# A change to a kernel

A Trainium2 kernel in raw Bass. Each change is traced through the code before it is run; then its result is given, and at the end why.

## The inputs

From the reference program:

~~~python
kernel_name = 'mk_conv_preact_d4_conv_nchw64_r2_cbf0e9'
~~~

The reference program's inputs, by name, type and shape:

~~~text
x: float32 [16, 32, 64, 64]
L0_conv_weight: float32 [32, 32, 6, 6]
L0_conv_bias: float32 [32]
L1_conv_offset_w: float32 [18, 32, 3, 3]
L1_conv_offset_b: float32 [18]
L1_conv_prelu_a: float32 [1]
L1_conv_dconv_w: float32 [32, 4, 3, 3]
L1_conv_dconv_b: float32 [32]
L2_conv_conv_w: float32 [4, 32, 32, 3, 3]
L2_conv_ds_w: float32 [32, 32, 1, 1]
L2_conv_bn_gamma: float32 [5, 32]
L2_conv_bn_beta: float32 [5, 32]
L2_conv_bn_mean: float32 [5, 32]
L2_conv_bn_var: float32 [5, 32]
L3_conv_W_conv: float32 [32, 32, 3, 3]
L3_conv_b_conv: float32 [32]
L3_conv_W_edge: float32 [32, 32]
L3_conv_W_att1: float32 [4, 32]
L3_conv_b_att1: float32 [4]
L3_conv_W_att2: float32 [32, 4]
L3_conv_b_att2: float32 [32]
~~~

## The kernel

This version passes the check below. Parts that the changes do not touch are left out, as marked.

~~~python
from contextlib import ExitStack
import concourse.bass as bass
from concourse import mybir
F32 = mybir.dt.float32
BF16 = mybir.dt.bfloat16
I32 = mybir.dt.int32
ALU = mybir.AluOpType
ACT = mybir.ActivationFunctionType
AX = mybir.AxisListType
N, C, H, W = 16, 32, 64, 64
STRIPS = 4
P = STRIPS * C
RS = H // STRIPS
PIX = RS * W
HALF = PIX // 2
PR = RS + 2
TAPS = 9
CORNERS = 4
FREQ = 6
TR, TC = RS // 4, W // 4
NT = TR * TC
SUB = PIX // 128
Q = STRIPS * SUB
OFFC = 2 * TAPS
PARTS = 8
JB = Q // PARTS
IDX = 4
RING = 2 * JB
PATCH = CORNERS * C
CONVS = 4
DT = 3
GTAPS = TAPS - DT
CHUNKS = (GTAPS + 3) // 4
SLOTS = PARTS * DT
DSEL = DT * Q
ITEMS = DT * PARTS
XW = W + 1
XL = PR * XW + 2
XG = (H + 2) * XW
SHIFTS = 3
TAPC = SHIFTS * C
GW = 11
WIN = GW + 1
PAIRS = 3
WQ = 4
WT = WIN // WQ
ROWS = 2 * PAIRS + WIN
EPS = 1e-5
RELU_SCALE = 10.0 / 255.0
HT_SCALE = 10.0 / 127.0
MIN_SCALE = 2e-16
THETA = 0.7
ROUND = 12582912.0
BLOCKS = -(-(H * XW + W) // P)
TROWS = BLOCKS * P
PATCHES = [range(8 * i, min(8 * i + 8, BLOCKS)) for i in range(-(-BLOCKS // 8))]
NPATCH = len(PATCHES)
S_DVE = ["moments0", "spread0", "norm0"]
S_PE = ["mean0", "var0"]
S_ACT = ["std0"]
A_DVE = ["freqs", "inverse", "x1", "moments1", "spread1", "norm1", "offsets_read", "index", "selectors", "columns", "weights"]
A_PE = ([f"freq{a}" for a in range(FREQ)] + ["mean1", "var1", "offconva", "offconvb", "offsets"]
        + [f"patch{j}" for j in range(NPATCH)] + ["coords"])
A_ACT = ([f"freq{a}" for a in range(FREQ)] + ["conv", "std1", "offconva", "offconvb"]
         + [f"patch{j}" for j in range(NPATCH)] + ["coords", "hats"])
C_DVE = ["moments2", "spread2", "norm2", "relu0", "down", "relu1", "relu2", "x3", "moments3", "spread3", "norm3", "edges",
         "out"]
C_PE = ["mean2", "var2", "conv0a", "conv0b", "downa", "downb", "conv1a", "conv1b", "conv2a", "conv2b", "conv3a",
        "conv3b", "mean3", "var3", "edgea", "edgeb", "squeeze", "excite"]
LAST_READ = {8: "downb", 11: "conv1b", 14: "conv2b", 17: "conv3b", 23: "excite"}
C_ACT = ["std2", "conv0a", "conv0b", "downa", "downb", "conv1a", "conv1b", "conv2a", "conv2b", "conv3a", "conv3b",
         "std3", "edgea", "edgeb", "squeeze", "excite"]
V_BIAS0, V_BIASD, V_GAMMA, V_BETA, V_MEAN, V_VAR, V_BIAS3, V_ATT2 = 0, 1, 2, 7, 12, 17, 22, 23
NVEC = 24
def chunk_start(k):
    return min(4 * k, GTAPS - 4)
def dense_tap(e):
    return DT - 1 - e
def block_at(g, j):
    return j * PARTS + g
def live(n):
    return not isinstance(n, int) or 0 <= n < N
def live_s(n):
    return not isinstance(n, int) or 0 <= n <= N
def known_zero(n):
    return isinstance(n, int) and n == 0
class Events:
    def __init__(self, sem, names):
        self.sem, self.names = sem, names
    def at(self, n, name):
        return n * len(self.names) + self.names.index(name) + 1
class Chain:
    def __init__(self, eng, sem):
        self.eng, self.sem, self.n = eng, sem, 0
    def add(self, ins):
        self.n += 1
        ins.then_inc(self.sem, 1)
        return self.n
    def upto(self, n):
        self.eng.wait_ge(self.sem, n)
    def join(self):
        self.eng.wait_ge(self.sem, self.n)
    def step(self, ins):
        self.add(ins)
        self.join()
    def restart(self):
        if self.n:
            self.join()
            self.eng.sem_clear(self.sem)
            self.n = 0
def schedule(eng, chain, slot, prepare=None):
    def period(n):
        for s in range(SLOTS):
            slot(n, s)
# ... lines 115 to 127 left out
def build(nc, x, w0, w1off, w1d, w2t, w2n, wds, w3t, w3e, watt1, watt2, vecs, off_bias, prelu_a, batt1, out):
    with ExitStack() as ctx:
        def sb(name, shape, dt=F32):
            return ctx.enter_context(nc.sbuf_tensor(name, shape, dt))
        def psum(name, shape):
            return ctx.enter_context(nc.psum_tensor(name, shape, F32))
        def sem(name):
            return ctx.enter_context(nc.semaphore(name))
        table = nc.dram_tensor("patch_table", [2 * TROWS, PATCH], F32).ap()
        coord_table = nc.dram_tensor("coord_table", [1 + 2 * ITEMS, ROWS * HALF], F32).ap()[1:, :]
        plane_act = nc.dram_tensor("plane_act", [C, XG + 2], BF16)
# ... lines 139 to 154 left out
        w_dense = sb("w_dense", [P, DT, 8, 4])
# ... lines 156 to 181 left out
        col_hat = [sb(f"col_hat{b}", [P, WT, HALF]) for b in range(3)]
# ... lines 183 to 199 left out
        ps_a = psum("ps_a", [P, 2, HALF])
        ps_y = psum("ps_y", [P, P])
        ps_w = psum("ps_w", [P, HALF])
        ps_r = psum("ps_r", [P, 2, HALF])
# ... lines 204 to 224 left out
        planes_cleared = sem("planes_cleared")
        plane_out = sem("plane_out")
        taps_a_in = sem("taps_a_in")
        taps_c_in = sem("taps_c_in")
        taps_act_in = sem("taps_act_in")
        bank_free = sem("bank_free")
        table_cleared = sem("table_cleared")
        table_out = sem("table_out")
        out_stored = sem("out_stored")
        image_in = sem("image_in")
        coords_out = sem("coords_out")
        row_in_in = [sem(f"row_in_in{b}") for b in range(2)]
        col_hat_in = [sem(f"col_hat_in{b}") for b in range(3)]
        gathered = [sem(f"gathered{j}") for j in range(RING)]
        idx_placed = sem("idx_placed")
        weighted = sem("weighted")
        image_ready = sem("image_ready")
        row_in_read = sem("row_in_read")
        select_made = sem("select_made")
        rows_made = sem("rows_made")
        tile_weighed = sem("tile_weighed")
        dense_folded = sem("dense_folded")
        turned = sem("turned")
        copied = sem("copied")
        folded = sem("folded")
        conv_saved = sem("conv_saved")
        x2_ready = sem("x2_ready")
        t_flat, v_flat = wino[:, 0], wino[:, 1]
        wino_t = t_flat.rearrange("p (a b) -> p a b", a=FREQ)
        wino_v = v_flat.rearrange("p (a r b c) -> p a r b c", a=FREQ, r=TR, b=FREQ)
        wino_m = v_flat.rearrange("p (a x) -> p a x", a=FREQ)
        c_flat = wino_c[:].rearrange("p r b c -> p (r b c)")
        wino_y = c_flat[:, 0:16 * NT].rearrange("p (w r t) -> p w r t", w=4, r=4)
        taps_a = wino[:].rearrange("p a b -> p (a b)")[0:TAPC, 0:XG]
        off_rows = c_flat[:, 0:PIX]
        assert 6 * Q * TAPS == PR * FREQ * TC
        off, off_t, cell = (c_flat[:, i * 2 * Q * TAPS:(i + 1) * 2 * Q * TAPS].rearrange("p (d q k) -> p d q k", d=2, k=TAPS)
                            for i in range(3))
        hat = t_flat[:, 4 * Q * TAPS:].rearrange("p (u d q k) -> p u d q k", u=2, d=2, k=TAPS)
        turned_in = t_flat[0:DSEL, 0:3 * P].rearrange("p (d s) -> p d s", d=3)
        sel_next = t_flat[:, 3 * P:3 * P + 3 * DSEL].rearrange("p (d s) -> p d s", d=3)
        assert ROWS * P == FREQ * TR * FREQ * TC and 3 * (P + DSEL) <= 4 * Q * TAPS
        coords_t = v_flat.rearrange("p (r s) -> p r s", s=P)[0:DSEL]
        image_next = t_flat[:, 0:PAIRS * WIN * C]
        lower = ps_w[:, 0:GTAPS * 2 * C].rearrange("p (k f) -> p k f", f=2 * C)
        w_part = ps_w[:, GTAPS * 2 * C:GTAPS * 2 * C + JB * GTAPS * CORNERS].rearrange("p (j k m) -> p j k m", j=JB, k=GTAPS)
        zeros = values[:, 0, 0, 0:4].rearrange("p k c -> p (k c)")
        def strip_rows(t):
            return t[:, 1:1 + PR * XW].rearrange("p (r w) -> p r w", w=XW)
        rows_a, rows_c = strip_rows(xn_a), strip_rows(xn_c)
        inner_a, inner_c, inner_act = (strip_rows(t)[:, 1:RS + 1, 0:W] for t in (xn_a, xn_c, act_c))
        def tap_rows(t):
            return t.rearrange("p (r w) -> p r w", w=XW)
        taps_c_rows = tap_rows(taps_c[:])
        taps_act = taps_c[:].bitcast(BF16)[:, 0:XG]
        def rows(t):
            return t.rearrange("p (r w) -> p r w", w=W)
# ... lines 282 to 284 left out
        def raw_part(n):
            nonlocal o
            o += n
            return raw[:, o - n:o]
# ... lines 289 to 300 left out
        def copies(dst, src, ks):
            for k in ks:
                dx, s = divmod(k, STRIPS)
                lo = 1 + XW + s * RS * XW if s > 0 else dx
                hi = 1 + XW + (s + 1) * RS * XW if s < STRIPS - 1 else dx + XG
                yield dst[dx * C:(dx + 1) * C, lo - dx:hi - dx], src[s * C:(s + 1) * C, lo - s * RS * XW:hi - s * RS * XW]
        def first_image(n):
            return known_zero(n)
        def last_image(n):
            return isinstance(n, int) and n == N - 1
        n_weight_dmas = 0
        block = ctx.enter_context(nc.Block())
        @block.sync
        def _(sp):
# ... lines 315 to 318 left out
            def load_x(n):
                for s in range(STRIPS):
                    sp.dma_start(x0[s * C:(s + 1) * C, :],
                                 x[bass.ds(n, 1), :, s * RS:(s + 1) * RS, :].rearrange("n c r w -> (n c) (r w)")
                                 ).then_inc(x_in, 16)
            def halo(t, done):
                sp.dma_start(t[C:P, 0, 0:W], t[0:P - C, RS, 0:W]).then_inc(done, 16)
                sp.dma_start(t[0:P - C, RS + 1, 0:W], t[C:P, 1, 0:W]).then_inc(done, 16)
            def copy_taps(dst, src, done, shared):
                for to, frm in copies(dst, src, range(0, SHIFTS * STRIPS, 2 if shared else 1)):
                    sp.dma_start(to, frm).then_inc(done, 16)
            def store_plane(dst, src, done):
                for s in range(STRIPS):
                    sp.dma_start(dst.ap()[:, 1 + XW + s * RS * XW:1 + XW + (s + 1) * RS * XW],
                                 src[s * C:(s + 1) * C, 1 + XW:1 + XW + RS * XW]).then_inc(done, 16)
            def load_taps(dst, plane, done):
                for dx in range(SHIFTS):
                    sp.dma_start(dst[dx * C:(dx + 1) * C, :], plane.ap()[:, dx:dx + XG]).then_inc(done, 16)
# ... lines 337 to 341 left out
            for s in range(STRIPS):
                sp.dma_start(offb[s * C:s * C + OFFC, :], off_bias).then_inc(vec_in, 16)
            sp.dma_start(slope[:], prelu_a.to_broadcast([P, 1])).then_inc(vec_in, 16)
            sp.wait_ge(zeroed, 4)
            for lo in (0, 1 + XW + STRIPS * RS * XW):
                sp.dma_start(plane_act.ap()[:, lo:lo + 1 + XW], act_c[0:C, 0:1 + XW]).then_inc(planes_cleared, 16)
            def load_later():
                for dst, src in later:
                    for s in range(STRIPS):
                        sp.dma_start(dst[s * C:(s + 1) * C, :], src).then_inc(weights_in, 16)
                for s in range(STRIPS):
                    sp.dma_start(w_att2[:, s * C:(s + 1) * C], watt2).then_inc(weights_in, 16)
                sp.dma_start(b_att1[:], batt1).then_inc(weights_in, 16)
                sp.dma_start(raw_dense, w1d[:, None, :].to_broadcast([C, WQ, TAPS * 4])).then_inc(weights_in, 16)
                sp.dma_start(raw_2t[0:TAPC, :], w2t).then_inc(weights_in, 16)
                sp.dma_start(raw_3t[0:TAPC, :], w3t).then_inc(weights_in, 16)
            n_weight_dmas = STRIPS * (len(later) + 1) + 4
            def load_cols(n, s):
                g, e = divmod(s, DT)
                part = coord_table[bass.ds((n % 2) * ITEMS + (dense_tap(e) * PARTS + g), 1), 2 * PAIRS * HALF:]
                if not known_zero(n) or s >= 3:
                    sp.wait_ge(dense_folded, (n * SLOTS + s - 2) * WT)
                if s == 0:
                    sp.wait_ge(coords_out, n * COORDS_OUT + COORDS_OUT)
                sp.dma_start(col_hat[s % 3][:].rearrange("p t x -> p (t x)"),
                             part.rearrange("o (w x) -> o w x", w=WQ).to_broadcast([C, WQ, WT * HALF])
                             ).then_inc(col_hat_in[s % 3], 16)
            def load_image(n):
                sp.wait_ge(table_out, (n + 1) * TABLE_OUT)
                for m in range(PAIRS):
                    for h in range(2):
                        src = table[bass.ds((n % 2) * TROWS + GW * (2 * m + h), H * XW), 0:2 * C]
                        sp.dma_start(image_next[h:P:2, m * WIN * C:(m + 1) * WIN * C].rearrange(
                            "p (u f) -> p u f", f=2 * C), src.rearrange("(y w) f -> y w f", w=XW)[:, 0:WIN:2]
                                     ).then_inc(image_in, 16)
            def store_patches(n, r):
                lo, hi = PATCHES[2 * r][0], PATCHES[-1 if r else 1][-1] + 1
                to = table[bass.ds((n % 2) * TROWS, TROWS), :].rearrange("(q p) f -> p q f", p=P)
                sp.wait_ge(a_act.sem, a_act.at(n, f"patch{NPATCH - 1 if r else 1}"))
                sp.dma_start(to[:, lo:hi, 0:2 * C], stage[:, lo:hi]).then_inc(table_out, 16)
                sp.dma_start(to[0:P - XW, lo:hi, 2 * C:], stage[XW:P, lo:hi]).then_inc(table_out, 16)
                lo = max(lo, 1)
                sp.dma_start(to[P - XW:P, lo - 1:hi - 1, 2 * C:], stage[0:XW, lo:hi]).then_inc(table_out, 16)
            def first(n, s):
                if s == 22:
                    sp.wait_ge(s_dve.sem, s_dve.at(n, "norm0"))
                    halo(rows_a, halo_a)
            def a(n, s):
                if s == 0 and known_zero(n):
                    load_later()
                    sp.dma_start(table.rearrange("(p q) f -> p q f", p=P),
# ... lines 393 to 399 left out
                if s in (17, 18):
                    if s == 17 and known_zero(n):
                        sp.wait_ge(table_cleared, 16)
                    store_patches(n, s - 17)
                if s == 21:
                    sp.wait_ge(a_act.sem, a_act.at(n, "hats"))
                    to = coord_table[bass.ds((n % 2) * ITEMS, ITEMS), :].rearrange("i (r j p) -> j i r p", r=ROWS, j=JB)
                    for j in range(JB):
                        sp.dma_start(to[j], coords_t[j * ITEMS:(j + 1) * ITEMS]).then_inc(coords_out, 16)
                if s == 22:
                    load_image(n)
            def c(n, s):
                if s == 3:
                    sp.wait_ge(c_dve.sem, c_dve.at(n, "norm2"))
                    copy_taps(taps_c[:], xn_c, taps_c_in, last_image(n))
                if s in (7, 10, 13) and not last_image(n):
                    i = (s - 7) // 3
                    sp.wait_ge(plane_out, n * (PLANE_OUT * (CONVS - 1)) + PLANE_OUT * (i + 1))
                    load_taps(taps_act, plane_act, taps_act_in)
                if s in (6, 9, 12):
                    sp.wait_ge(c_dve.sem, c_dve.at(n, f"relu{(s - 6) // 3}"))
                    if known_zero(n) and s == 6:
                        sp.wait_ge(planes_cleared, 16 * 2)
                    if last_image(n):
# ... lines 424 to 435 left out
            def slot(n, s):
                ahead = s + 2
                if live(n + ahead // SLOTS) and s != SLOTS - 2:
                    load_cols(n + ahead // SLOTS, ahead % SLOTS)
                if live_s(n + 2):
                    first(n + 2, s)
                if live(n + 1):
                    a(n + 1, s)
                    if s == SLOTS - 2:
                        load_cols(n + 1, 0)
                if live(n - 1):
                    c(n - 1, s)
# ... lines 448 to 451 left out
        def _(pool):
# ... lines 453 to 480 left out
            with pool.Fori(0, N) as n:
                with pool.Fori(0, PARTS // IDX) as quad:
                    pool.wait_ge(table_out, (n + 1) * TABLE_OUT)
                    for h in range(IDX):
                        pool.wait_ge(idx_placed, n * PARTS + quad * IDX + (h + 1))
                        for j in range(JB):
                            pool.wait_ge(weighted, freed)
                            pool.reg_add(freed, freed, 1)
                            for k in range(GTAPS):
                                i = j * GTAPS + k
                                nc.gpsimd.indirect_dma_start(
                                    out=ring[j][:, h % 2, k, :], out_offset=None, in_=table,
                                    in_offset=bass.IndirectOffsetOnAxis(ap=idx_part[:, h, i:i + 1], axis=0),
                                ).then_inc(gathered[(h % 2) * JB + j], 16)
        @block.scalar
        def _(act):
# ... lines 497 to 506 left out
            def prepare_rest():
                act.wait_ge(prep_pe, 1)
                nc.scalar.copy(w_down[:], ps_c[:, 0, 0:P]).then_inc(prep_act, 1)
            def place(n, g):
                if not known_zero(n) or g >= IDX:
                    act.wait_ge(weighted, (n * PARTS + g - 3) * JB + RING)
                nc.scalar.copy(idx_part[:, g % IDX, :].rearrange("p (j k) -> p j k", k=GTAPS),
                               idx_next[:].rearrange("p (j g k) -> p g j k", g=PARTS, k=GTAPS)[:, g]
                               ).then_inc(idx_placed, 1)
            def load_rows(n, s):
                g, e = divmod(s, DT)
                part = coord_table[bass.ds((n % 2) * ITEMS + (dense_tap(e) * PARTS + g), 1), 0:2 * PAIRS * HALF]
                if not known_zero(n) or s >= 2:
                    act.wait_ge(row_in_read, n * SLOTS + s - 1)
                if s == 0:
                    act.wait_ge(coords_out, n * COORDS_OUT + COORDS_OUT)
                nc.scalar.dma_start(row_in[s % 2][:].rearrange("p m x -> p (m x)"),
                                    part.rearrange("o (h x) -> o h x", h=2).to_broadcast([H, 2, PAIRS * HALF])
                                    ).then_inc(row_in_in[s % 2], 16)
            def make_select(n, s):
                u = n * SLOTS + s
                act.wait_ge(row_in_in[s % 2], (n * (SLOTS // 2) + s // 2 + 1) * 16)
                if not known_zero(n) or s >= 2:
                    act.wait_ge(rows_made, (u - 1) * WT)
                sel = select[s % 2][:]
                nc.scalar.activation(sel, row_in[s % 2][:], ACT.Abs, bias=minus_row[:]).then_inc(row_in_read, 1)
                act.wait_ge(row_in_read, u + 1)
                nc.scalar.activation(sel, sel, ACT.Relu, bias=one_col[:], scale=-1.0).then_inc(select_made, 1)
            def place_image(n, ts):
                act.wait_ge(image_in, n * (16 * 2 * PAIRS) + 16 * 2 * PAIRS)
                new = image_next.rearrange("p (m t w c) -> p m t c w", m=PAIRS, t=WT, w=WQ)
                for t in ts:
                    if not known_zero(n):
                        act.wait_ge(rows_made, n * (SLOTS * WT) - (WT - 1 - t))
                    nc.scalar.copy(image[:, :, t].rearrange("p m (c w) -> p m c w", w=WQ), new[:, :, t]).then_inc(image_ready, 1)
            def turn(n, g, k):
                part = n * PARTS + g
                act.wait_ge(turned, part * CHUNKS + (k + 1))
                if not known_zero(n) or g > 0:
                    act.wait_ge(folded, (part - 1) * CHUNKS + (k + 1))
                nc.scalar.copy(samples[:, k, :], ps_t[:]).then_inc(copied, 1)
            def save_conv(n, g):
                part = n * PARTS + g
                if g == 0 and not known_zero(n):
                    act.wait_ge(x2_ready, n)
                act.wait_ge(folded, (part + 1) * CHUNKS)
                nc.scalar.activation(conv_out[:, g * P:(g + 1) * P], ps_y[:], ACT.Identity,
                                     bias=vec[:, V_BIASD:V_BIASD + 1]).then_inc(conv_saved, 1)
            def std(e_pe, e_act, n, which, mv, ps):
                act.wait_ge(e_pe.sem, e_pe.at(n, "var" + which))
                nc.scalar.activation(mv[:, 4:5], ps[:, 0, 1:2], ACT.Sqrt, bias=eps_col[:]).then_inc(e_act.sem, 1)
            def freq(n, f):
                act.wait_ge(a_pe.sem, a_pe.at(n, f"freq{f}"))
                nc.scalar.copy(wino_m[:, f, :], ps_a[:, f % 2, 0:FREQ * NT]).then_inc(a_act.sem, 1)
            def first_conv(n):
                act.wait_ge(a_dve.sem, a_dve.at(n, "inverse"))
                dst = x1_next[:].rearrange("p (t r c w) -> p w r t c", t=TR, r=4, c=TC, w=4)
                src = wino_y.rearrange("p w r (t c) -> p w r t c", c=TC)
                for y in range(4):
                    if y == 3:
                        chain.join()
                    ins = nc.scalar.activation(dst[:, y], src[:, y], ACT.Identity, bias=vec[:, V_BIAS0:V_BIAS0 + 1])
                    if y < 3:
                        chain.add(ins)
                ins.then_inc(a_act.sem, 1)
            def offsets(n):
                for h in range(2):
                    act.wait_ge(a_pe.sem, a_pe.at(n, "offconv" + "ab"[h]))
                    nc.scalar.activation(off_rows[:, h * HALF:(h + 1) * HALF], ps_a[:, h], ACT.Identity,
                                         bias=offb[:]).then_inc(a_act.sem, 1)
            def patches(n, js):
                for j in js:
                    qs = PATCHES[j]
                    if j == 0 and not known_zero(n):
                        act.wait_ge(table_out, n * TABLE_OUT)
                    act.wait_ge(a_pe.sem, a_pe.at(n, f"patch{j}"))
                    nc.scalar.copy(stage[:, qs[0]:qs[-1] + 1].rearrange("p q f -> p (q f)"),
                                   ps_a[:, j % 2, 0:len(qs) * 2 * C]).then_inc(a_act.sem, 1)
            def affine(n, name, i):
                for h in range(2):
                    act.wait_ge(c_pe.sem, c_pe.at(n, name + "ab"[h]))
                    nc.scalar.activation(t_c[:, h * HALF:(h + 1) * HALF] if i < 4 else t_d[:, h * HALF:(h + 1) * HALF],
                                         ps_c[:, h], ACT.Identity, bias=bn_bias[:, i:i + 1],
                                         scale=bn_scale[:, i:i + 1]).then_inc(c_act.sem, 1)
# ... lines 591 to 627 left out
            def first_late(n, s):
                if s == 21:
                    std(s_pe, s_act, n, "0", mv_s, ps_a)
            def a_late(n, s):
                if s == 9:
                    first_conv(n)
                if s == 11:
                    std(a_pe, a_act, n, "1", mv_a, ps_a)
                if s == 16:
                    patches(n, (0, 1))
                if s == 17:
                    patches(n, (4,))
                if s == 19:
                    act.wait_ge(a_pe.sem, a_pe.at(n, "coords"))
                    nc.scalar.copy(turned_in.rearrange("p d s -> p (d s)"), ps_a[0:DSEL, 0, 0:3 * P]).then_inc(a_act.sem, 1)
            def c_late(n, s):
                if s == 2:
                    std(c_pe, c_act, n, "2", mv_c, ps_c)
                if s == 22:
                    act.wait_ge(c_pe.sem, c_pe.at(n, "squeeze"))
                    nc.scalar.activation(hidden[:], ps_c[0:4, 0, 0:1], ACT.Relu, bias=b_att1[:],
                                         scale=1.0 / (H * W)).then_inc(c_act.sem, 1)
            def share_copies(dst, src, done):
                for to, frm in copies(dst, src, range(1, SHIFTS * STRIPS, 2)):
                    nc.scalar.dma_start(to, frm).then_inc(done, 16)
            def a_copies(n, s):
                if s == 12:
                    act.wait_ge(a_dve.sem, a_dve.at(n, "norm1"))
                    share_copies(taps_a, xn_a, taps_a_in)
            def c_copies(n, s):
                if s in (3, 19):
                    act.wait_ge(c_dve.sem, c_dve.at(n, "norm2" if s == 3 else "norm3"))
                    share_copies(taps_c[:], xn_c, taps_c_in)
                if s in (6, 9, 12):
                    act.wait_ge(c_dve.sem, c_dve.at(n, f"relu{(s - 6) // 3}"))
                    share_copies(taps_act, act_c, taps_act_in)
            def rows_ahead(n, s):
                if live(n + (s + 2) // SLOTS):
                    load_rows(n + (s + 2) // SLOTS, (s + 2) % SLOTS)
# ... lines 667 to 703 left out
        def _(dve):
# ... lines 705 to 773 left out
            def moments(x_t, bn, mv, signal):
                for h in range(2):
                    chain.add(v.bn_stats(bn[:, h, :], x_t[:, h * HALF:(h + 1) * HALF]))
                chain.join()
                v.bn_aggr(mv[:, 0:2], bn[:].rearrange("p h s -> p (h s)")).then_inc(signal, 1)
            def spread(mv, mean_ps, n, which, e_dve, e_pe):
                dve.wait_ge(e_pe.sem, e_pe.at(n, "mean" + which))
                dve.wait_ge(e_dve.sem, e_dve.at(n, "moments" + which))
                chain.step(v.tensor_copy(mv[:, 2:3], mean_ps))
                chain.step(v.tensor_tensor(mv[:, 3:4], mv[:, 0:1], mv[:, 2:3], ALU.subtract))
                chain.step(v.tensor_tensor(mv[:, 3:4], mv[:, 3:4], mv[:, 3:4], ALU.mult))
                v.tensor_tensor(mv[:, 3:4], mv[:, 3:4], mv[:, 1:2], ALU.add).then_inc(e_dve.sem, 1)
            def normalise(inner, x_t, mv, n, which, e_dve, e_act):
                dve.wait_ge(e_act.sem, e_act.at(n, "std" + which))
                chain.step(v.reciprocal(mv[:, 5:6], mv[:, 4:5]))
                v.tensor_scalar(inner, rows(x_t[:]), mv[:, 2:3], mv[:, 5:6], ALU.subtract, ALU.mult
                                ).then_inc(e_dve.sem, 1)
            stt = v.scalar_tensor_tensor
            def temps(n, inner):
                return [wino_t[:, i, 0:n].rearrange("p (a b) -> p a b", b=inner) for i in range(6)]
            def terms(d, t, half):
                if half == 0:
                    chain.add(stt(t[0], d[2], -4.0, d[4], ALU.mult, ALU.add))
                    chain.add(stt(t[1], d[1], -4.0, d[3], ALU.mult, ALU.add))
                    chain.add(v.tensor_tensor(t[2], d[4], d[2], ALU.subtract))
                else:
                    chain.add(v.tensor_tensor(t[3], d[3], d[1], ALU.subtract))
                    chain.add(stt(t[4], d[0], 4.0, d[4], ALU.mult, ALU.add))
                    chain.add(stt(t[5], d[1], 4.0, d[5], ALU.mult, ALU.add))
            def sums(d, t, to, half):
                chain.join()
                if half == 0:
                    chain.add(v.tensor_tensor(to[1], t[0], t[1], ALU.add))
                    chain.add(v.tensor_tensor(to[2], t[0], t[1], ALU.subtract))
                    chain.add(stt(to[3], t[3], 2.0, t[2], ALU.mult, ALU.add))
                else:
                    chain.add(stt(to[4], t[3], -2.0, t[2], ALU.mult, ALU.add))
                    chain.add(stt(to[0], d[2], -5.0, t[4], ALU.mult, ALU.add))
                    chain.join()
                    return stt(to[5], d[3], -5.0, t[5], ALU.mult, ALU.add)
            def inverse_head(m, t, to, half):
                chain.join()
                if half == 0:
                    chain.add(v.tensor_tensor(t[0], m[1], m[2], ALU.add))
                    chain.add(v.tensor_tensor(t[1], m[1], m[2], ALU.subtract))
                    chain.add(v.tensor_tensor(t[2], m[3], m[4], ALU.add))
                else:
                    chain.add(v.tensor_tensor(t[3], m[3], m[4], ALU.subtract))
                    chain.add(v.tensor_tensor(t[4], m[0], t[0], ALU.add))
                    chain.join()
                    chain.add(stt(to[1], t[3], 2.0, t[1], ALU.mult, ALU.add))
            def inverse_tail(m, t, to):
                chain.join()
                chain.add(stt(to[2], t[2], 4.0, t[0], ALU.mult, ALU.add))
                chain.add(stt(t[5], t[3], 8.0, t[1], ALU.mult, ALU.add))
                chain.join()
                chain.step(v.tensor_tensor(to[0], t[4], t[2], ALU.add))
                return v.tensor_tensor(to[3], t[5], m[5], ALU.add)
            def first(n, s, q):
                at = (s, q)
                if at == (19, 1):
                    dve.wait_ge(x_in, (n + 1) * (16 * STRIPS))
                    moments(x0, bn_s, mv_s, s_dve.sem)
                if at == (20, 2):
                    spread(mv_s, ps_a[:, 0, 0:1], n, "0", s_dve, s_pe)
                if at == (22, 0):
                    if not known_zero(n):
                        dve.wait_ge(taps_a_in, n * COPIES_IN)
                    normalise(inner_a, x0, mv_s, n, "0", s_dve, s_act)
            def a(n, s, q):
# ... lines 844 to 856 left out
                if at == (0, 1):
                    dve.wait_ge(halo_a, n * 32 + 32)
                    dve.wait_ge(s_dve.sem, s_dve.at(n, "norm0"))
                    if not known_zero(n):
                        dve.wait_ge(image_ready, n * WT)
                        dve.wait_ge(a_pe.sem, a_pe.at(n - 1, "coords"))
                        dve.wait_ge(coords_out, n * COORDS_OUT)
# ... lines 864 to 952 left out
                if at == (19, 0):
                    chain.join()
                    chain.step(v.tensor_scalar(sel_next[:, 2], sel_next[:, 2], ROUND, ROUND, ALU.add, ALU.subtract))
                    for i in range(DT):
                        if i == DT - 1:
                            chain.join()
                        ins = stt(to[1][:, i], to[2][:, i], -float(GW), by_part(off[:, 1])[:, i], ALU.mult, ALU.add)
                        if i < DT - 1:
                            chain.add(ins)
                    ins.then_inc(a_dve.sem, 1)
# ... lines 963 to 971 left out
                if at == (20, 1):
                    chain.join()
                    for w in range(WIN):
                        ins = v.tensor_scalar(coords_t[:, 2 * PAIRS + WT * (w % WQ) + w // WQ], turned_in[:, 1], float(w),
                                              None, ALU.subtract)
                        if w == WIN - 2:
# ... lines 978 to 995 left out
                    chain.join()
                    for i in range(CORNERS):
                        if i == CORNERS - 1:
                            chain.join()
                        ins = v.tensor_tensor(w_cur[:, :, :, i], hat[:, i // 2, 0, :, 0:GTAPS],
                                              hat[:, i % 2, 1, :, 0:GTAPS], ALU.mult)
                        if i < CORNERS - 1:
                            chain.add(ins)
                    ins.then_inc(a_dve.sem, 1)
            def add_conv(n):
                dve.wait_ge(conv_saved, (n + 1) * PARTS)
                if not known_zero(n):
                    dve.wait_ge(c_dve.sem, c_dve.at(n - 1, "out"))
                v.tensor_tensor(x2[:], conv_out[:], x1_cur[:], ALU.add).then_inc(x2_ready, 1)
            def weigh_tile(n, s, t):
                tile = (n * SLOTS + s) * WT + t
                if t == 0:
                    dve.wait_ge(col_hat_in[s % 3], (n * (SLOTS // 3) + s // 3 + 1) * 16)
                dve.wait_ge(rows_made, tile + 1)
                hat_t = col_hat[s % 3][:, t]
                v.tensor_tensor(hat_t, ps_r[:, (s + t) % 2], hat_t, ALU.mult).then_inc(tile_weighed, 1)
            def gathered_tile(g, j):
                return ring[j][:, g % 2]
            def weigh_corners(n, g, j):
                dve.wait_ge(gathered[(g % 2) * JB + j], n * (16 * GTAPS * (PARTS // 2)) + (g // 2 + 1) * 16 * GTAPS)
                corners = gathered_tile(g, j).rearrange("p k (m c) -> p k m c", c=C)
                by_corner = w_part[:, j, :, :, None].to_broadcast([P, GTAPS, CORNERS, C])
                chain.add(v.tensor_tensor(lower.rearrange("p k (m c) -> p k m c", c=C), corners[:, :, 2:],
                                          by_corner[:, :, 2:], ALU.mult))
                return chain.add(v.tensor_tensor(corners[:, :, 0:2], corners[:, :, 0:2], by_corner[:, :, 0:2], ALU.mult))
            def add_rows(g, j):
                upper = gathered_tile(g, j)[:, :, 0:2 * C]
                return chain.add(v.tensor_tensor(upper, upper, lower, ALU.add))
            def take_weights(g):
                return chain.add(v.tensor_copy(w_part, w_cur[:].rearrange("p (j g) k m -> p g j k m", g=PARTS)[:, g]))
            def add_columns(n, g, j):
                part, tile = n * PARTS + g, gathered_tile(g, j)
                if not known_zero(n) or g >= 2:
                    dve.wait_ge(turned, (part - 1) * CHUNKS)
                v.tensor_tensor(values[:, g % 2, j], tile[:, :, 0:C], tile[:, :, C:2 * C], ALU.add
                                ).then_inc(weighted, 1)
            summed = [0]
            def gathered_block(n, s, q):
                g, e = divmod(s, DT)
                m, h = (n, g + 1) if g < PARTS - 1 else (n + 1, 0)
                if e == 0 and live(n):
                    if q == 0:
                        if s > 0:
                            chain.upto(summed[0])
                        add_columns(n, g, 1)
                        summed[0] = weigh_corners(n, g, 2)
                    if q == 1:
                        chain.upto(summed[0])
                        chain.upto(add_rows(g, 2))
                        add_columns(n, g, 2)
                    if q == 2:
                        summed[0] = weigh_corners(n, g, 3)
                if e == 1 and live(n):
                    if q == 0:
                        chain.upto(summed[0])
                        summed[0] = add_rows(g, 3)
                    if q == 1:
                        chain.upto(summed[0])
                        add_columns(n, g, 3)
                if e == 2 and live(m):
                    if q == 0:
                        if s == SLOTS - 1:
                            dve.wait_ge(a_dve.sem, a_dve.at(m, "weights"))
                        chain.upto(take_weights(h))
                        summed[0] = weigh_corners(m, h, 0)
                    if q == 1:
                        chain.upto(summed[0])
                        chain.upto(add_rows(h, 0))
                        add_columns(m, h, 0)
                    if q == 2:
                        chain.upto(weigh_corners(m, h, 1))
                        summed[0] = add_rows(h, 1)
            M = ROUND
            def to_relu(dst, state, tmp):
                chain.step(v.tensor_scalar(tmp, state, HT_SCALE / RELU_SCALE, M, ALU.mult, ALU.add))
                return v.tensor_scalar(dst, rows(tmp), M, None, ALU.subtract)
            def rounded_plus(dst, t, rest):
                chain.step(v.tensor_scalar(t, t, M, M + 127.0, ALU.add, ALU.min))
                chain.add(stt(dst, t, M - 127.0, rest, ALU.max, ALU.subtract))
# ... lines 1080 to 1149 left out
                if at == (18, 1):
                    spread(mv_c, ps_c[:, 0, 0:1], n, "3", c_dve, c_pe)
                if at == (19, 0):
                    normalise(inner_c, x3, mv_c, n, "3", c_dve, c_act)
                if at == (21, 1):
                    dve.wait_ge(halo_c, n * 32 + 32)
                    dve.wait_ge(c_dve.sem, c_dve.at(n, "norm3"))
                    chain.add(v.tensor_tensor(rows(td_), rows_c[:, 0:RS, 0:W], rows_c[:, 2:RS + 2, 0:W],
                                              ALU.subtract))
                if at == (21, 2):
                    chain.join()
                    stt(td_, td_, -1.0, td_, ALU.mult, ALU.max).then_inc(c_dve.sem, 1)
                if at == (23, 1):
                    dve.wait_ge(c_act.sem, c_act.at(n, "excite"))
                    stt(y_out, tc_, attn[:], x3, ALU.mult, ALU.add).then_inc(c_dve.sem, 1)
            def slot(n, s):
                if s == SLOTS - 1 and first_image(n + 1):
                    prepare_rest()
                for q in range(WT):
                    if live(n):
                        weigh_tile(n, s, q)
                    gathered_block(n, s, q)
                    if (s, q) == (1, 2) and live(n):
                        if not known_zero(n):
                            dve.wait_ge(x2_ready, n)
                        chain.step(v.tensor_copy(x1_cur[:], x1_next[:]))
                    if live(n - 1):
                        c(n - 1, s, q)
                    if live(n + 1):
                        a(n + 1, s, q)
                    if live_s(n + 2):
                        first(n + 2, s, q)
            dve.wait_ge(off_in, 16)
            chain.step(v.tensor_copy(w_off[:, :, 0:OFFC], raw_off[0:TAPC, :].rearrange("p (k o) -> p k o", o=OFFC)))
            dve.wait_ge(idents_ready, 2)
            dve.wait_ge(grid_ready, 1)
            chain.step(v.tensor_scalar(minus_row[:], minus_row[:], 0.5, 0.25, ALU.mult, ALU.add))
            chain.step(v.tensor_scalar(minus_row[:], minus_row[:], ROUND, ROUND, ALU.add, ALU.subtract))
            dve.wait_ge(zeroed, 4)
            schedule(dve, chain, slot)
        @block.tensor
        def _(pe):
            mm = nc.tensor.matmul
            pe.wait_ge(idents_ready, 2)
            pe.wait_ge(prep_act, STRIPS)
            def prepare_rest():
                pe.wait_ge(prep_dve, PREP_DVE)
                nc.tensor.transpose(ps_c[:, 0, 0:P], down_nat, ident[:]).then_inc(prep_pe, 1)
                pe.wait_ge(prep_act, STRIPS + 2)
            def mean(e_dve, e_pe, n, which, mv, ps):
                pe.wait_ge(e_dve.sem, e_dve.at(n, "moments" + which))
                mm(ps[:, 0, 0:1], same_channel[:], mv[:, 0:1], start=True, stop=True).then_inc(e_pe.sem, 1)
            def var(e_dve, e_pe, n, which, mv, ps):
                pe.wait_ge(e_dve.sem, e_dve.at(n, "spread" + which))
                mm(ps[:, 0, 1:2], same_channel[:], mv[:, 3:4], start=True, stop=True).then_inc(e_pe.sem, 1)
            def flat_w(w, k):
                return w[:, k].rearrange("p s c -> p (s c)")
            def first(n, s, q):
                if (s, q) == (20, 0):
                    if not known_zero(n):
                        pe.wait_ge(a_act.sem, a_act.at(n - 1, "coords"))
                    mean(s_dve, s_pe, n, "0", mv_s, ps_a)
                if (s, q) == (21, 1):
                    var(s_dve, s_pe, n, "0", mv_s, ps_a)
            def a(n, s, q):
                at = (s, q)
                if s in (4, 5, 6) and q == 2:
                    if s == 4:
                        pe.wait_ge(a_dve.sem, a_dve.at(n, "freqs"))
                    for f in range(2 * (s - 4), 2 * (s - 3)):
                        if f >= 2:
                            pe.wait_ge(a_act.sem, a_act.at(n, f"freq{f - 2}"))
                        for b_ in range(FREQ):
                            ins = mm(ps_a[:, f % 2, b_ * NT:(b_ + 1) * NT], flat_w(w_freq, f * FREQ + b_),
                                     wino_v[:, f, :, b_, :], start=True, stop=True)
                        ins.then_inc(a_pe.sem, 1)
# ... lines 1226 to 1256 left out
            def patch(n, j):
                for i, q in enumerate(PATCHES[j]):
                    ins = nc.tensor.transpose(ps_a[:, j % 2, i * 2 * C:(i + 1) * 2 * C],
                                              taps_a[0:2 * C, 1 + XW + q * P:1 + XW + (q + 1) * P], ident[0:2 * C, 0:2 * C])
                ins.then_inc(a_pe.sem, 1)
            def conv_half(ps, h, w, k0, src, last=True):
                for dy in range(3):
                    for s in range(STRIPS):
                        r0 = s * RS + h * (RS // 2) + dy
                        ins = mm(ps[s * C:(s + 1) * C, h], w[:, k0 + dy], src[:, r0:r0 + RS // 2, 0:W], start=(dy == 0),
                                 stop=(last and dy == 2))
                return ins
            def row_tile(n, s, t):
                tile = (n * SLOTS + s) * WT + t
                if t == 0:
                    pe.wait_ge(select_made, n * SLOTS + s + 1)
                if s == 0:
                    pe.wait_ge(image_ready, n * WT + (t + 1))
                if not known_zero(n) or s > 0 or t == 2:
                    pe.wait_ge(tile_weighed, tile - 1)
                for m in range(PAIRS):
                    ins = mm(ps_r[:, (s + t) % 2], image[:, m, t], select[s % 2][:, m], start=(m == 0),
                             stop=(m == PAIRS - 1))
                ins.then_inc(rows_made, 1)
            def fold_dense(n, s):
                g, e = divmod(s, DT)
                if e == 0 and (not known_zero(n) or g > 0):
                    pe.wait_ge(conv_saved, n * PARTS + g)
                for t in range(WT):
                    pe.wait_ge(tile_weighed, (n * SLOTS + s) * WT + t + 1)
                    for j in range(JB):
                        ins = mm(ps_y[j * C:(j + 1) * C, :],
                                 w_dense[:, DT - 1 - e].rearrange("p g o -> p (g o)"),
                                 col_hat[s % 3][:, t, j * P:(j + 1) * P], start=(e == 0 and t == 0), stop=False)
                    ins.then_inc(dense_folded, 1)
            def turn(n, g, k):
                part = n * PARTS + g
                if k == 0:
                    pe.wait_ge(weighted, part * JB + (RING + JB))
                    if not known_zero(n) or g > 0:
                        pe.wait_ge(copied, part * CHUNKS)
                else:
                    pe.wait_ge(copied, part * CHUNKS + k)
                for j in range(JB):
                    ins = nc.tensor.transpose(ps_t[:, j * P:(j + 1) * P],
                                              values[:, g % 2, j, chunk_start(k):chunk_start(k) + 4].rearrange("p k c -> p (k c)"), ident[:])
                ins.then_inc(turned, 1)
            def fold(n, g, k):
                pe.wait_ge(copied, (n * PARTS + g) * CHUNKS + (k + 1))
                for j in range(JB):
                    ins = mm(ps_y[j * C:(j + 1) * C, :],
                             w_dconv[:, k].rearrange("p g o -> p (g o)"), samples[:, k, j * P:(j + 1) * P], start=False,
                             stop=(k == CHUNKS - 1))
                ins.then_inc(folded, 1)
            def second_bank(n, s):
                if live(n + 1):
                    pe.wait_ge(copied, ((n + 1) * PARTS + s // DT) * CHUNKS + CHUNKS)
            def c(n, s, q):
                at = (s, q)
# ... lines 1316 to 1326 left out
                if at == (6, 1):
                    for h in range(2):
                        pe.wait_ge(c_act.sem, c_act.at(n, "conv0" + "ab"[h]))
                        mm(ps_c[:, h], w_down[:], rows_c[:, 1 + h * (RS // 2):1 + (h + 1) * (RS // 2), 0:W], start=True,
                           stop=True).then_inc(c_pe.sem, 1)
                if at in ((8, 2), (11, 2), (14, 2)):
                    i = (s - 5) // 3
                    pe.wait_ge(c_act.sem, c_act.at(n, "downb" if i == 1 else f"conv{i - 1}b"))
                    pe.wait_ge(c_dve.sem, c_dve.at(n, f"relu{i - 1}"))
                    pe.wait_ge(taps_act_in, n * ((CONVS - 1) * TAPS_IN) + (COPIES_IN if last_image(n) else TAPS_IN) * i)
                    for h in range(2):
                        if h == 1:
# ... lines 1339 to 1344 left out
                if at == (21, 2):
# ... lines 1346 to 1350 left out
                    for h in range(2):
                        mm(ps_c[:, h], w_edge[:].rearrange("p s c -> p (s c)"), t_d[:, h * HALF:(h + 1) * HALF],
                           start=False, stop=True).then_inc(c_pe.sem, 1)
                if at == (22, 1):
                    pe.wait_ge(c_act.sem, c_act.at(n, "edgeb"))
                    mm(ps_c[0:4, 0, 0:1], w_att1[:], pool_c[:, 0:1], start=True, stop=False)
                    mm(ps_c[0:4, 0, 0:1], w_att1[:], pool_c[:, 1:2], start=False, stop=True).then_inc(c_pe.sem, 1)
                if at == (22, 2):
                    pe.wait_ge(c_act.sem, c_act.at(n, "squeeze"))
                    mm(ps_c[:, 1, 0:1], w_att2[:], hidden[:], start=True, stop=True).then_inc(c_pe.sem, 1)
            def slot(n, s):
                g, e = divmod(s, DT)
# ... lines 1363 to 1378 left out
            def fold_before(n, s):
                n, s = (n, s - 1) if s > 0 else (n - 1, SLOTS - 1)
                if not live(n):
                    return
                fold_dense(n, s)
                g, e = divmod(s, DT)
                if e == DT - 1:
                    for k in range(CHUNKS):
                        fold(n, g, k)
            schedule(pe, Chain(pe, None), slot, prepare_rest)
PREP_DVE = 3
PLANE_OUT = STRIPS * 16
TAPS_IN = SHIFTS * 16
COPIES_IN = SHIFTS * STRIPS * 16
COORDS_OUT = JB * 16
TABLE_OUT = 6 * 16
_IN = ["x", "w0", "w1off", "w1d", "w2t", "w2n", "wds", "w3t", "w3e", "watt1", "watt2", "vecs", "off_bias", "prelu_a",
       "batt1"]
def kernel(x, L0_conv_weight, L0_conv_bias, L1_conv_offset_w, L1_conv_offset_b, L1_conv_prelu_a, L1_conv_dconv_w,
# ... lines 1398 to 1425 left out
    args = [nc.dram_tensor(k, host[k].shape, F32, kind="ExternalInput").ap() for k in _IN]
    out = nc.dram_tensor("out", [N, C, H, W], F32, kind="ExternalOutput").ap()
# ... lines 1428 to 1431 left out
~~~

## The check

Each version is built for the chip and then run in the instruction-level simulator with its race detector on. The run must end, and the outputs must be finite and agree with the reference within bounds. A version can fail by a data race, a semaphore race, a deadlock, NaN or inf, wrong values, a read of memory that it has not written, or a refusal by the build. The simulator fills memory that was never written with NaN and refuses most reads of bytes that still belong to an earlier tile. The race detector takes semaphore waits and drains, with what follows from them, as order. Queue order serves between TensorE's matmuls and transposes, except in the row-tile case below; on another engine it does not order a compute instruction's write after an earlier compute instruction's read, whatever the distance. It also counts as data races, when nothing orders them, two engines on one PSUM bank and 32-partition quadrant, reads included; two matmuls from different row tiles of one tiling mode into one bank and quadrant; and two Pool instructions in which different Q7 cores both read or both write the same 16 partitions, the cores being counted from each operand's start partition. A wait on an engine's compute instruction covers its earlier compute instructions. Most reads of SBUF or PSUM bytes last written under another tensor's name are refused, padding included.

## Change 1, to the kernel above

~~~diff
--- before.py
+++ after.py
@@ -243,6 +243,7 @@
         select_made = sem("select_made")
         rows_made = sem("rows_made")
         tile_weighed = sem("tile_weighed")
+        tiles_summed = sem("tiles_summed")
         dense_folded = sem("dense_folded")
         turned = sem("turned")
         copied = sem("copied")
@@ -360,7 +361,7 @@
                 g, e = divmod(s, DT)
                 part = coord_table[bass.ds((n % 2) * ITEMS + (dense_tap(e) * PARTS + g), 1), 2 * PAIRS * HALF:]
                 if not known_zero(n) or s >= 3:
-                    sp.wait_ge(dense_folded, (n * SLOTS + s - 2) * WT)
+                    sp.wait_ge(dense_folded, n * SLOTS + s - 2)
                 if s == 0:
                     sp.wait_ge(coords_out, n * COORDS_OUT + COORDS_OUT)
                 sp.dma_start(col_hat[s % 3][:].rearrange("p t x -> p (t x)"),
@@ -1014,6 +1015,16 @@
                 dve.wait_ge(rows_made, tile + 1)
                 hat_t = col_hat[s % 3][:, t]
                 v.tensor_tensor(hat_t, ps_r[:, (s + t) % 2], hat_t, ALU.mult).then_inc(tile_weighed, 1)
+            def sum_tiles(n, s, t):
+                hats = col_hat[s % 3]
+                if t == 1:
+                    dve.wait_ge(tile_weighed, (n * SLOTS + s) * WT + 2)
+                    tiles_added[0] = chain.add(v.tensor_tensor(hats[:, 0], hats[:, 0], hats[:, 1], ALU.add))
+                else:
+                    dve.wait_ge(tile_weighed, (n * SLOTS + s) * WT + WT)
+                    chain.upto(tiles_added[0])
+                    v.tensor_tensor(hats[:, 0], hats[:, 0], hats[:, 2], ALU.add).then_inc(tiles_summed, 1)
+            tiles_added = [0]
             def gathered_tile(g, j):
                 return ring[j][:, g % 2]
             def weigh_corners(n, g, j):
@@ -1168,6 +1179,11 @@
                 for q in range(WT):
                     if live(n):
                         weigh_tile(n, s, q)
+                    before = (n, s - 1) if s > 0 else (n - 1, SLOTS - 1)
+                    if q == 0 and live(before[0]):
+                        sum_tiles(*before, 2)
+                    if q == WT - 1 and live(n):
+                        sum_tiles(n, s, 1)
                     gathered_block(n, s, q)
                     if (s, q) == (1, 2) and live(n):
                         if not known_zero(n):
@@ -1282,13 +1298,11 @@
                 g, e = divmod(s, DT)
                 if e == 0 and (not known_zero(n) or g > 0):
                     pe.wait_ge(conv_saved, n * PARTS + g)
-                for t in range(WT):
-                    pe.wait_ge(tile_weighed, (n * SLOTS + s) * WT + t + 1)
-                    for j in range(JB):
-                        ins = mm(ps_y[j * C:(j + 1) * C, :],
-                                 w_dense[:, DT - 1 - e].rearrange("p g o -> p (g o)"),
-                                 col_hat[s % 3][:, t, j * P:(j + 1) * P], start=(e == 0 and t == 0), stop=False)
-                    ins.then_inc(dense_folded, 1)
+                pe.wait_ge(tiles_summed, n * SLOTS + s + 1)
+                for j in range(JB):
+                    ins = mm(ps_y[j * C:(j + 1) * C, :], w_dense[:, DT - 1 - e].rearrange("p g o -> p (g o)"),
+                             col_hat[s % 3][:, 0, j * P:(j + 1) * P], start=(e == 0), stop=False)
+                ins.then_inc(dense_folded, 1)
             def turn(n, g, k):
                 part = n * PARTS + g
                 if k == 0:
~~~

### Trace

1. The diff by hunk.
- Hunk 1: new semaphore `tiles_summed`.
- Hunk 2: the SP wait in `load_cols` on `dense_folded` loses the factor `WT`; it guards the DMA into `col_hat[s % 3]`.
- Hunk 3: new DVE function `sum_tiles`: two in-place adds into `col_hat[s % 3][:, 0]`; waits on `tile_weighed` and the DVE chain; increments `tiles_summed`; a Python list `tiles_added` carries a chain count.
- Hunk 4: the DVE `slot` calls `sum_tiles(*before, 2)` at q = 0 and `sum_tiles(n, s, 1)` at q = 2.
- Hunk 5: PE `fold_dense` waits on `tiles_summed`, reads tile 0 only, four matmuls into `ps_y`, one `dense_folded` increment, `start=(e == 0)`.

2. Constants. WIN = 12, WQ = 4, WT = 3, DT = 3, PARTS = 8, SLOTS = 24, PIX = 1024, HALF = 512, SUB = 8, Q = 32, JB = 4. Write u = 24n + s.

3. Is the sum the same? The old matmuls used `w_dense[:, DT - 1 - e]` for every t, into the same `ps_y[j * C:(j + 1) * C, :]`. So W·h0 + W·h1 + W·h2 = W·(h0 + h1 + h2), up to fp32 rounding. The first write per quadrant j at e = 0 still has `start` set, and j × 128 columns for j = 0..3 cover the 512 of HALF. Values agree.

4. Operands. `hats[:, 0]`, `hats[:, 1]`, `hats[:, 2]` are fp32 SBUF slices [128, 512], all from partition 0, with output exactly equal to the first input. Legal on VectorE. The bytes are written under the name `col_hat` by the DMA and by `weigh_tile`. No memory is added.

5. First add. At q = 2 of slot u, `weigh_tile` t = 2 issues, then `dve.wait_ge(tile_weighed, 3u + 2)`. One increment per tile: u = 0 needs 2 (tiles 0, 1), u = 1 needs 5, u = 383 needs 1151. Tiles 0 and 1 of the slot are complete before tile 0 is read and rewritten. All increments come from VectorE, whose queue the Trainium skill, "PSUM — Partial Sum Buffer", gives as strict FIFO, and the check lets a wait on one instruction cover earlier ones.

6. Second add. At q = 0 of slot u + 1 it waits `tile_weighed` ≥ 3u + 3: 3, 6, and 1152 for u = 383, which is tile 2 of slot u. It touches `col_hat[u % 3]`; SLOTS is a multiple of 3, so s = 23 uses buffer 2 and the next s = 0 uses buffer 0. The `weigh_tile` just before it works on another buffer and `ps_r`.

7. Is the second add ordered after the first? The line is `chain.upto(tiles_added[0])`. Within one period the count is monotone and the wait names the first add. Across the boundary s = 23 → s = 0 the count was taken in an earlier trace of the period. `Chain.restart` joins, clears the semaphore and sets `n = 0`; an old count waited after such a clear refers to nothing in the new count.

8. The printed code treats this very boundary specially. In `gathered_block`, `summed[0]` is set at e = 2, q = 2 and consumed at e = 0, q = 0 by `if s > 0: chain.upto(summed[0])`. At s = 0 the wait is skipped, and `add_columns` reads what `add_rows` wrote with no printed wait of its own. That read is ordered only by a join between slot 23 and slot 0, and the only printed join outside the slot bodies is in `restart`, which also clears. The call site lies in `schedule`, which is left out. The guard also places the restart: if it came at every slot, `chain.upto(summed[0])` at s > 0 would be stale as well. So the printed lines indicate one clear per period, between s = 23 and s = 0.

9. Follow the new call at that boundary. `sum_tiles` has no `s` guard. At slot (n, 0), q = 0, with `live(n - 1)`, it calls `sum_tiles(n - 1, 23, 2)` and issues `wait_ge(chain.sem, K)`, K being the count from slot 23, q = 2 of the period traced before. In period 0 `gathered_block` alone adds per group of three slots: e = 0 gives 2 + 1 + 2, e = 1 gives 1, e = 2 gives 3 + 1 + 3, so 13, about 100 over eight groups, plus 23 earlier first adds and the steps of `a` and `first`. K is above 100. After the clear the semaphore is 0, and no chain instruction precedes this wait in slot 0: `weigh_tile` increments `tile_weighed`. Only VectorE instructions increment the DVE chain semaphore through `chain.add`, and they stand behind the wait. It never passes.

10. When is it first met? In period n = −1 (or earlier) `live(n)` is false, so `tiles_added[0]` stays 0, and at (0, 0) `before` = (−1, 23) is not live as an integer. If period 0 were traced with a symbolic n, K = 0 would be emitted in the loop body instead; the `known_zero(n)` tests show that n = 0 is traced as an integer. The next period, integer 1 or a loop body starting at 1, has `live(n - 1)` true and carries K from period 0. VectorE stops at (1, 0), q = 0. PE then stops at `tiles_summed` ≥ 24 in `fold_dense(0, 23)`, and SP stops on `dense_folded`.

11. Is anything met earlier, in period 0? SP: `load_cols` for slot u waits `dense_folded` ≥ u − 2: u = 3 needs 1, the fold of slot 0, the last user of buffer 0. That fold waited `tiles_summed` ≥ 1, which covers both adds and the weighing of slot 0, so the DMA overwrite of all three tiles is ordered. For u = 24 it needs 22, the fold of slot 21, also buffer 0. Counts match one increment per fold.

12. PE: the removed loop held the waits on `tile_weighed` 3u + 1..3u + 3; `tiles_summed` ≥ u + 1 follows from 3u + 3. `ps_r` reuse keeps its own wait in `row_tile`, `tile_weighed` ≥ tile − 1. The `conv_saved` wait stays.

13. A new cycle inside a period? `fold_dense(u)` now needs VectorE to pass `weigh_tile(u + 1, 0)`, which needs `rows_made` ≥ 3(u + 1) + 1, the first `row_tile` of slot u + 1, and `col_hat_in` for u + 1, which of the folds needs only that of u − 2. `fold_before` is called from the PE `slot`, whose body is left out, so whether `row_tile(n, s, 0)` precedes it cannot be read. If it follows, the result is a deadlock already at slot 1; otherwise this place closes.

14. The tail: the second add for (15, 23) needs a period n = 16, which `add_conv` and `c(n - 1, …)` need as well; it repeats the wait of step 9.

15. Weighing. Values, operands and the `col_hat` reuse close on printed lines. The unguarded `chain.upto(tiles_added[0])` at s = 0 waits for a count above 100 on a semaphore that the guard `if s > 0` and `restart` show to be cleared at that point; this holds on every schedule. The possible PE order cycle of step 13 leads to the same kind of failure. A pass needs the chain count to survive the period boundary, which the printed guard speaks against. The forecast is a deadlock at the start of period 1.

Verdict before the run: it deadlocks (chance of passing: 12 in 100).

### Result

The version deadlocked.

~~~text
DeadlockException: Deadlock detected!
simulate(): machine quiescent with 23 timeline(s) still parked — deadlock:
  Core 0: DVE waits for an instruction of its own.
  The program has branches, so an instruction said to be still to come may never run.
  Core 0: DVE is stuck at I-4082 (TensorTensor, kernel.py:1026): dve_chain (Sem107) is 0 and must be >= 228. DVE I-4094 (TensorTensor, kernel.py:1034) would add 1, but comes 4 instructions after this wait, on the same engine; 460 more instructions would add to it.
  Core 0: ACT is stuck at I-1790 (Activation, kernel.py:554): folded (Sem160) is 14 and must be >= 16. PE I-7023 (Matmult, kernel.py:1321) would add 1, but comes 8 instructions after I-7007, where PE is stuck; 33 more instructions would add to it.
  Core 0: PE is stuck at I-7007 (Matmult, kernel.py:1303): tiles_summed 
~~~

## Trying a fix

Step 9 found this fault: DVE waits at I-4082 for `dve_chain` (Sem107) >= 228, and it is 0. The call for s = 23 must skip `chain.upto(tiles_added[0])`; the join in `restart`, likely run between slots 23 and 0, already orders the first add. The message is cut after `tiles_summed`.

~~~diff
--- before.py
+++ after.py
@@ -1023,5 +1023,6 @@
                 else:
                     dve.wait_ge(tile_weighed, (n * SLOTS + s) * WT + WT)
-                    chain.upto(tiles_added[0])
+                    if s < SLOTS - 1:
+                        chain.upto(tiles_added[0])
                     v.tensor_tensor(hats[:, 0], hats[:, 0], hats[:, 2], ALU.add).then_inc(tiles_summed, 1)
             tiles_added = [0]
~~~

Inside `sum_tiles`, s names the slot being summed, so only the call across the period boundary loses its wait. The join before the clear stands in for it, as `gathered_block` relies on with `if s > 0`. DVE had already passed `weigh_tile(1, 0, 0)`, so the PE order held through period 0 and at this boundary. A later cycle in left-out lines, or a restart that does not join, remains a small risk. Chance of passing: 90 in 100.

The patched version passed the check.

The patched version passed, so the boundary wait was the only fault the check saw; it was not run on a chip. The patch cures the fault and gives up no overlap. That `restart` runs between slots 23 and 0 was a guess at left-out lines. The forecast's "a restart that does not join" is no risk here: the printed `restart` joins before `sem_clear` whenever its count is not zero.

## Why change 1 failed

A chain count is valid only until the next clear of its semaphore. The rule comes from `Chain.restart`, which joins, runs `sem_clear` and sets `self.n = 0`. Before the change, `if s > 0` kept `chain.upto(summed[0])` off this boundary. A chip would hang too (not run): the Trainium skill, "Debugging Trainium Hangs", names unsatisfiable semaphore waits as a usual cause.

The trace in hindsight. Step 9 decided it; its bound "above 100" holds, with K = 228. It rested on step 8, which inferred the left-out `restart` call from `if s > 0`; the semaphore at 0 confirms that.

Step 8 has two false phrases. "no printed wait of its own": `add_columns` waits on `turned`, though not on the chain. "the only printed join outside the slot bodies is in `restart`": three `chain.step` calls before `schedule(dve, chain, slot)` also join.

The PE order cycle of step 13 is settled: `folded` reached 14 and the patched version passes, so it is absent. Step 10's SP stall is outside the printed message. Step 14 rested on left-out lines.

To carry over. When a change saves a chain count in one slot and waits for it in the next, check the boundary from the last slot to slot 0, where the semaphore may be joined and cleared. An existing guard such as `if s > 0` around a similar wait can mark that boundary.
